# Broadcast rows of B and C for the state scan: regrouping of the two PSUM banks by pipeline step, with the tensor engine's waits, the bank indices and the vector engine's waits that follow

A Trainium2 kernel in raw Bass, reviewed for correctness before it was run.

## The reference

~~~python
import numpy as np
import jax
import jax.numpy as jnp
def _softmax(x, axis=-1):
    return jax.nn.softmax(x, axis=axis)
def _gelu(x):
    return jax.nn.gelu(x, approximate=True)
def _silu(x):
    return jax.nn.silu(x)
def _sigmoid(x):
    return jax.nn.sigmoid(x)
def _layernorm(x, axis=-1, eps=1e-05):
    m = jnp.mean(x, axis=axis, keepdims=True)
    v = jnp.var(x, axis=axis, keepdims=True)
    return (x - m) / jnp.sqrt(v + eps)
def _scatter_add(tgt, idx, src, axis=0):
    return tgt.at[idx].add(src)
def _segment_sum(src, seg, n):
    return jax.ops.segment_sum(src, seg, n)
kernel_name = 'mk_macaron_d1_jaxref_r4_6ff480'
def setup_inputs(seed: int=0):
    np.random.seed(seed)
    _w = jnp.asarray
    def _L0_attn_setup():
        import jax, jax.numpy as jnp
        import numpy as np
        B, L, D_INNER, D_STATE, DT_RANK = (4, 256, 512, 16, 128)
        key = jax.random.key(seed)
        ks = jax.random.split(key, 4)
        x = jax.random.normal(ks[0], (B, L, D_INNER), dtype=jnp.float32)
        W_x = jax.random.normal(ks[1], (DT_RANK + 2 * D_STATE, D_INNER), dtype=jnp.float32) * 0.02
        W_dt = jax.random.uniform(ks[2], (D_INNER, DT_RANK), dtype=jnp.float32, minval=-0.1, maxval=0.1)
        b_dt = jax.random.normal(ks[3], (D_INNER,), dtype=jnp.float32) * 0.02
        A_log = jnp.log(jnp.tile(jnp.arange(1, D_STATE + 1, dtype=jnp.float32)[None, :], (D_INNER, 1)))
        D_param = jnp.ones((D_INNER,), dtype=jnp.float32)
        return {'x': x, 'W_x': W_x, 'W_dt': W_dt, 'b_dt': b_dt, 'A_log': A_log, 'D_param': D_param}
    _L0_attn_in = _L0_attn_setup()
    def _L0_ffn_setup():
        import jax, jax.numpy as jnp
        import numpy as np
        EPS = 1e-08
        def _quantize(w):
            gamma = jnp.mean(jnp.abs(w))
            return jnp.clip(jnp.round(w / (gamma + EPS)), -1.0, 1.0)
        def _bitlinear(x, w):
            return jnp.matmul(x, _quantize(w).T)
        key = jax.random.key(seed)
        k1, k2, k3, k4 = jax.random.split(key, 4)
        d, h = (512, 1408)
        x = jax.random.normal(k1, (4, 512, d), dtype=jnp.float32)
        w1 = jax.random.normal(k2, (h, d), dtype=jnp.float32)
        w2 = jax.random.normal(k3, (h, d), dtype=jnp.float32)
        w3 = jax.random.normal(k4, (d, h), dtype=jnp.float32)
        return {'x': x, 'w1': w1, 'w2': w2, 'w3': w3}
    _L0_ffn_in = _L0_ffn_setup()
    _d = {'L0_attn_x': _L0_attn_in['x'], 'L0_attn_W_x': _L0_attn_in['W_x'], 'L0_attn_W_dt': _L0_attn_in['W_dt'], 'L0_attn_b_dt': _L0_attn_in['b_dt'], 'L0_attn_A_log': _L0_attn_in['A_log'], 'L0_attn_D_param': _L0_attn_in['D_param'], 'L0_ffn_w1': _L0_ffn_in['w1'], 'L0_ffn_w2': _L0_ffn_in['w2'], 'L0_ffn_w3': _L0_ffn_in['w3']}
    _x0 = _d['L0_attn_x']
    _d['L0_attn_x'] = jax.random.normal(jax.random.fold_in(jax.random.key(seed), 1), (1, 2048, 512), dtype=_x0.dtype)
    del _x0
    return _d
def reference(L0_attn_x, L0_attn_W_x, L0_attn_W_dt, L0_attn_b_dt, L0_attn_A_log, L0_attn_D_param, L0_ffn_w1, L0_ffn_w2, L0_ffn_w3):
    def _L0_attn_ref(x, W_x, W_dt, b_dt, A_log, D_param):
        import jax, jax.numpy as jnp
        import numpy as np
        B, L, D_INNER, D_STATE, DT_RANK = (4, 256, 512, 16, 128)
        Bn, Ln, Din = x.shape
        xz = jnp.einsum('bld,kd->blk', x, W_x)
        dt_raw = xz[..., :DT_RANK]
        b_ssm = xz[..., DT_RANK:DT_RANK + D_STATE]
        c_ssm = xz[..., DT_RANK + D_STATE:]
        dt = jax.nn.softplus(jnp.einsum('blr,dr->bld', dt_raw, W_dt) + b_dt)
        a = -jnp.exp(A_log)
        d_a = jnp.exp(dt[..., None] * a[None, None])
        dbx = dt[..., None] * b_ssm[:, :, None, :] * x[..., None]
        def step(h, inp):
            da_t, dbx_t, c_t = inp
            h = da_t * h + dbx_t
            y = jnp.einsum('bdn,bn->bd', h, c_t)
            return (h, y)
        h0 = jnp.zeros((Bn, Din, D_STATE), dtype=x.dtype)
        _, ys = jax.lax.scan(step, h0, (jnp.swapaxes(d_a, 0, 1), jnp.swapaxes(dbx, 0, 1), jnp.swapaxes(c_ssm, 0, 1)))
        y = jnp.swapaxes(ys, 0, 1)
        return y + x * D_param
    def _L0_ffn_ref(x, w1, w2, w3):
        import jax, jax.numpy as jnp
        import numpy as np
        EPS = 1e-08
        def _quantize(w):
            gamma = jnp.mean(jnp.abs(w))
            return jnp.clip(jnp.round(w / (gamma + EPS)), -1.0, 1.0)
        def _bitlinear(x, w):
            return jnp.matmul(x, _quantize(w).T)
        x1 = _bitlinear(x, w1)
        x2 = _bitlinear(x, w2)
        hidden = jax.nn.sigmoid(x1) * x2
        return _bitlinear(hidden, w3)
    x = L0_attn_x
    x = x + 0.5 * _L0_ffn_ref(_layernorm(x, axis=-1), L0_ffn_w1, L0_ffn_w2, L0_ffn_w3)
    x = x + _L0_attn_ref(_layernorm(x, axis=-1), L0_attn_W_x, L0_attn_W_dt, L0_attn_b_dt, L0_attn_A_log, L0_attn_D_param)
    x = x + 0.5 * _L0_ffn_ref(_layernorm(x, axis=-1), L0_ffn_w1, L0_ffn_w2, L0_ffn_w3)
    return x
_drawn_inputs = setup_inputs
def setup_inputs(seed=0):
    import zlib
    import numpy as np
    out = dict(_drawn_inputs(seed))
    spreads = {'L0_attn_D_param': (1.0, 0.6)}
    factors = {'L0_attn_W_x': 8.0, 'L0_attn_W_dt': 8.0, 'L0_attn_b_dt': 34.483, 'L0_attn_A_log': 8.0}
    for name, (base, spread) in spreads.items():
        noise = np.random.default_rng([zlib.crc32(name.encode()), seed]).standard_normal(out[name].shape)
        drawn = base * np.exp(spread * noise) if base else spread * noise
        out[name] = jnp.asarray(drawn.astype(out[name].dtype))
    for name, factor in factors.items():
        out[name] = (out[name] * factor).astype(out[name].dtype)
    return out
~~~

## The kernel before

This version deadlocked:

~~~text
DeadlockException: Deadlock detected!
simulate(): machine quiescent with 59 timeline(s) still parked — deadlock:
  core 0 I-4607: parked on SemWait { wait: SyncWait { sync_type: semaphore, id: 171, ant_name: Some("scan_done"), wait_mode: sem_ge_imm, wait_value: Some(6), wait_reg: None }, receive_overhead_ns: 8 }
  core 0 I-4608: parked on DeviceAcquire { device: Engine { engine: Activation, component: WAIT_STAGE }, role: OTHER, parts: DeviceParts { mask: 65535, mode: 0 } }
  core 0 I-4610: parked on DeviceAcquire { device: Engine { engine: Activation, component: WAIT_STAGE }, role: OTHER, parts: DeviceParts { mask: 65535, mode: 0 } }
  core 0 I-4611: parked on DeviceAcquire { device: Engine { engine: Activation, component: WAIT_STAGE }, role: OTHER, parts: DeviceParts { mask: 65535, mode: 0 } }
  core 0 I-4613: parked on DeviceAcquire { device: Engine { engine: Activation, component: WAIT_STAGE }, role: OTHER, parts: DeviceParts { mask: 65535, mode: 0 } }
  core 0 I-4615: parked on DeviceAcquire { device: Engine { engine: Activation, component: WAIT_STAGE }, role: OTHER, parts: DeviceParts { mask: 65535, mode: 0 } }
  core 0 I-4617: parked on DeviceAcquire { device: Engine { engine: Activation, component: WAIT_STAGE }, role: OTHER, parts: DeviceParts { mask: 65535, mode: 0 } }
  core 0 I-4619: parked on DeviceAcquire { device: Engine { engine: Activation, component: WAIT_STAGE }, role: OTHER, parts: DeviceParts { mask: 65535, mode: 0 } }
[cut]
~~~

~~~python
from contextlib import ExitStack
import concourse.bass as bass
from concourse import mybir
F32 = mybir.dt.float32
F16 = mybir.dt.float16
BF16 = mybir.dt.bfloat16
ALU = mybir.AluOpType
ACT = mybir.ActivationFunctionType
P = 128
T, D, H = 2048, 512, 1408
NS, RANK = 16, 128
KD, KH = D // P, H // P
TC = 256
NC = T // TC
BC = 2 * NS
BC3 = 3 * BC
LN_EPS, Q_EPS = 1e-5, 1e-8
X_SCALE = 32.0
HID_SCALE = 2 * X_SCALE
def macaron(nc, xT, w_xT, w_dtT, b_dt, a_log, d_param, w1T, w2T, w3T, outT):
    ctx = ExitStack()
    with ctx:
        ctx.enter_context(nc.allow_non_contiguous_dma(reason="small per-channel parameters"))
        def sb(name, shape, dt=F32):
            return ctx.enter_context(nc.sbuf_tensor(name, shape, dt))
        def pb(name, shape):
            return ctx.enter_context(nc.psum_tensor(name, shape, F32))
        def sem(name):
            return ctx.enter_context(nc.semaphore(name))
        q1 = sb("q1", [P, KD, H], F16)
        q2 = sb("q2", [P, KD, H], F16)
        q3 = sb("q3", [P, KH, D], F16)
        shared = sb("shared", [P, 3 * KD * H])
        w_raw = [shared[:, i * KD * H:(i + 1) * KD * H] for i in range(3)]
        h_all = shared[:, 0:NS * KD * TC].rearrange("p (n k t) -> p n k t", n=NS, k=KD)
        wx = sb("wx", [P, KD, RANK])
        wbc = sb("wbc", [P, KD, BC3])
        wdt = sb("wdt", [P, D])
        a_neg = sb("a_neg", [P, KD, NS])
        bdt = sb("bdt", [P, KD])
        dpar = sb("dpar", [P, KD])
        mean_w = sb("mean_w", [P, P])
        ones = sb("ones", [P, P])
        sel = sb("sel", [BC3, BC], BF16)
        part_sum = sb("part_sum", [P, 3, KD])
        thr = sb("thr", [P, 3, 2])
        gam = sb("gam", [P, 3])
        zero_eps = sb("zero_eps", [P, 2])
        x_in = sb("x_in", [P, KD, TC])
        x1 = sb("x1", [P, KD, TC])
        x1d = sb("x1d", [P, 2, KD, TC])
        xln = sb("xln", [P, KD, TC])
        x2 = sb("x2", [P, KD, TC])
        centred = sb("centred", [P, KD, TC])
        square = sb("square", [P, KD, TC])
        std = sb("std", [P, TC])
        rstd = sb("rstd", [P, TC])
        x_hi = sb("x_hi", [P, 2, KD, TC], F16)
        x_lo = sb("x_lo", [P, 2, KD, TC], F16)
        tanh = sb("tanh", [P, 2, TC])
        hid = sb("hid", [P, 3, TC])
        hid_hi = sb("hid_hi", [P, KH, TC], F16)
        hid_lo = sb("hid_lo", [P, KH, TC], F16)
        dt_raw = sb("dt_raw", [P, TC])
        dt = sb("dt", [P, 2, KD, TC])
        u = sb("u", [P, 2, KD, TC])
        bc_parts = sb("bc_parts", [BC3, 2, TC], BF16)
        bc_rest = sb("bc_rest", [BC3, TC])
        dbx = sb("dbx", [P, 2, KD, TC])
        prod = sb("prod", [P, 2, KD, TC])
        y = sb("y", [P, 2, KD, TC])
        sp_e, sp_l, sp_t = square, x1, centred
        decay = [pb(f"decay{i}", [P, 2, TC]) for i in range(2)]
        bc_row = [pb(f"bc_row{i}", [P, 2, TC]) for i in range(2)]
        up = [pb(f"up{i}", [P, 2, TC]) for i in range(2)]
        stat = pb("stat", [P, 2, TC])
        down = pb("down", [P, 2, TC])
        w_loaded = [[sem(f"w{m}_{q}_loaded") for q in range(KD)] for m in range(3)]
        params_loaded = sem("params_loaded")
        x_loaded, out_stored = sem("x_loaded"), sem("out_stored")
        consts_ready, sel_zeroed, sel_step = sem("consts_ready"), sem("sel_zeroed"), sem("sel_step")
        abs_summed, gamma_summed, thr_step = sem("abs_summed"), sem("gamma_summed"), sem("thr_step")
        below_ready, quantised = sem("below_ready"), sem("quantised")
        a_exp, a_ready = sem("a_exp"), sem("a_ready")
        ln_mean = [sem(f"ln{i}_mean") for i in range(3)]
        ln_centred = [sem(f"ln{i}_centred") for i in range(3)]
        ln_square = [sem(f"ln{i}_square") for i in range(3)]
        ln_var = [sem(f"ln{i}_var") for i in range(3)]
        ln_std = [sem(f"ln{i}_std") for i in range(3)]
        ln_rstd = [sem(f"ln{i}_rstd") for i in range(3)]
        ln_out = [sem(f"ln{i}_out") for i in range(3)]
        ln_hi = [sem("ffn1_in_hi"), None, sem("ffn2_in_hi")]
        ln_lo = [sem("ffn1_in_lo"), None, sem("ffn2_in_lo")]
        up_done, tanh_done, hid_done = sem("up_done"), sem("tanh_done"), sem("hid_done")
        hi_done, lo_done = sem("hid_hi_done"), sem("hid_lo_done")
        down_done, down_read = sem("down_done"), sem("down_read")
        xz_done, dt_raw_done, bc_step = sem("xz_done"), sem("dt_raw_done"), sem("bc_step")
        z_done, z_read = sem("z_done"), sem("z_read")
        sp_exp, sp_w, sp_ln, sp_pool = sem("sp_exp"), sem("sp_w"), sem("sp_ln"), sem("sp_pool")
        u_done, x1d_done = sem("u_done"), sem("x1d_done")
        bc_done, decay_done = sem("bc_row_done"), sem("decay_done")
        dbx_done, scan_done = sem("dbx_done"), sem("scan_done")
        prod_done, y_done, x2_done = sem("prod_done"), sem("y_done"), sem("x2_done")
        def ffn1_pass(chunk):
            return chunk if isinstance(chunk, int) and chunk < 2 else 2 * (chunk - 1)
        def ffn2_pass(chunk):
            return chunk + NC if isinstance(chunk, int) and chunk >= NC - 2 else 2 * chunk + 3
        UP1 = {0: [0, 1, 2], 1: [3, 4], 2: [5, 6], 3: [7, 8], 4: [9, 10]}
        DOWN1 = {5: [0], 6: [1]}
        UP2 = {7: [0, 1], 8: [2, 3], 9: [4, 5], 10: [6, 7], 11: [8, 9], 12: [10]}
        DOWN2 = {13: [0], 14: [1]}
        def first(c):
            return isinstance(c, int) and c == 0
        def last(c):
            return isinstance(c, int) and c == NC - 1
        def before_last(c):
            return isinstance(c, int) and c == NC - 2
        def scan_all(engine, scan_chunk):
            scan_chunk(0, 0)
            with engine.Fori(0, (NC - 4) // 2) as i:
                for j in range(2):
                    scan_chunk(2 * i + 1 + j, (1 + j) % 2)
            for c in range(NC - 3, NC):
                scan_chunk(c, c % 2)
        def slot3(h):
            return h % 3
        def bcast(row):
            return row.unsqueeze(1).to_broadcast([P, KD, TC])
        block = ctx.enter_context(nc.Block())
        @block.sync
        def _(sp):
            x_v = xT.rearrange("(k p) t -> p k t", p=P)
            out_v = outT.rearrange("(k p) t -> p k t", p=P)
            w_v = [w.rearrange("(k p) h -> p k h", p=P) for w in (w1T, w2T, w3T)]
            wx_v = w_xT.rearrange("(k p) r -> p k r", p=P)
            def load_x(c, tok):
                nc.sync.dma_start(x_in[:, :, :], x_v[:, :, tok]).then_inc(x_loaded, 16)
            def load_w(m):
                n_tiles = KD if m < 2 else KH
                width = H if m < 2 else D
                raw = w_raw[m].rearrange("p (k h) -> p k h", k=n_tiles)
                cuts = [n_tiles * q // KD for q in range(KD + 1)]
                for q in range(KD):
                    nc.sync.dma_start(raw[:, cuts[q]:cuts[q + 1], :],
                                      w_v[m][:, cuts[q]:cuts[q + 1], :]).then_inc(w_loaded[m][q], 16)
            load_x(0, slice(0, TC))
            load_w(0)
            load_w(1)
            load_w(2)
            nc.sync.dma_start(wx[:, :, :], wx_v[:, :, 0:RANK]).then_inc(params_loaded, 16)
            for r in range(3):
                nc.sync.dma_start(wbc[:, :, r * BC:(r + 1) * BC], wx_v[:, :, RANK:RANK + BC]).then_inc(params_loaded, 16)
            nc.sync.dma_start(wdt[:, :], w_dtT).then_inc(params_loaded, 16)
            nc.sync.dma_start(a_neg[:, :, :], a_log.rearrange("(k p) n -> p k n", p=P)).then_inc(params_loaded, 16)
            nc.sync.dma_start(bdt[:, :], b_dt.rearrange("(k p) -> p k", p=P)).then_inc(params_loaded, 16)
            nc.sync.dma_start(dpar[:, :], d_param.rearrange("(k p) -> p k", p=P)).then_inc(params_loaded, 16)
            sp.wait_ge(down_read, 2)
            load_x(1, slice(TC, 2 * TC))
            def scan_chunk(c, par):
                if not last(c) and not (isinstance(c, int) and c + 2 >= NC):
                    sp.wait_ge(down_read, 2 * ffn1_pass(c + 1) + 2)
                    load_x(c + 2, tokens(c + 2))
                if not first(c):
                    sp.wait_ge(down_read, 2 * ffn2_pass(c - 1) + 2)
                    store(c - 1)
            def tokens(c):
                return slice(c * TC, (c + 1) * TC) if isinstance(c, int) else bass.ds(c * TC, TC)
            def store(c):
                nc.sync.dma_start(out_v[:, :, tokens(c)], x2[:, :, :]).then_inc(out_stored, 16)
            scan_chunk(0, 0)
            with sp.Fori(1, NC - 2) as c:
                scan_chunk(c, None)
            scan_chunk(NC - 2, None)
            scan_chunk(NC - 1, None)
            sp.wait_ge(down_read, 2 * ffn2_pass(NC - 1) + 2)
            store(NC - 1)
            sp.wait_ge(out_stored, 16 * NC)
        @block.tensor
        def _(pe):
            def mm(out, lhsT, rhs, start, stop):
                return nc.tensor.matmul(out, lhsT, rhs, start=start, stop=stop)
            def ln_mean_of(i, count, src):
                for k in range(KD):
                    ins = mm(stat[:, 0, :], mean_w[:, :], src[:, k, :], k == 0, k == KD - 1)
                ins.then_inc(ln_mean[i], 1)
            def ln_var_of(i, count):
                pe.wait_ge(ln_square[i], count)
                for k in range(KD):
                    ins = mm(stat[:, 1, :], mean_w[:, :], square[:, k, :], k == 0, k == KD - 1)
                ins.then_inc(ln_var[i], 1)
            def ffn_up(f, odd, which, h):
                unit = KH * f + h
                bank = up[(odd + h) % 2]
                if not (isinstance(f, int) and unit < 2):
                    pe.wait_ge(hid_done, unit - 1)
                for j, q in enumerate((q1, q2)):
                    n = 0
                    for k in range(KD):
                        for part in (x_hi, x_lo):
                            ins = mm(bank[:, j, :], q[:, k, h * P:(h + 1) * P], part[:, which, k, :], n == 0, n == 2 * KD - 1)
                            n += 1
                ins.then_inc(up_done, 1)
            def ffn_down(f, pair):
                if not (isinstance(f, int) and f == 0 and pair == 0):
                    pe.wait_ge(down_read, 2 * f + pair)
                pe.wait_ge(hi_done, KH * f + KH)
                pe.wait_ge(lo_done, KH * f + KH)
                for j in range(2):
                    m = 2 * pair + j
                    n = 0
                    for h in range(KH):
                        for part in (hid_hi, hid_lo):
                            ins = mm(down[:, j, :], q3[:, h, m * P:(m + 1) * P], part[:, h, :], n == 0, n == 2 * KH - 1)
                            n += 1
                ins.then_inc(down_done, 1)
            def project_xz(c):
                pe.wait_ge(ln_out[1], c + 1)
                for k in range(KD):
                    mm(stat[:, 0, :], wx[:, k, :], xln[:, k, :], k == 0, k == KD - 1)
                pe.wait_ge(ln_std[1], c + 1)
                for k in range(KD):
                    ins = mm(stat[0:BC3, 1, :], wbc[:, k, :], xln[:, k, :], k == 0, k == KD - 1)
                ins.then_inc(xz_done, 1)
            def project_dt(c, pair):
                pe.wait_ge(dt_raw_done, c + 1)
                pe.wait_ge(bc_step, 5 * c + 2)
                if pair == 1:
                    pe.wait_ge(z_read, KD * c + 2)
                for j in range(2):
                    m = 2 * pair + j
                    ins = mm(stat[:, j, :], wdt[:, m * P:(m + 1) * P], dt_raw[:, :], True, True)
                ins.then_inc(z_done, 1)
            def bc_rows(c, n, par):
                g = NS * c + n
                pe.wait_ge(bc_step, 5 * c + 5)
                if not (isinstance(g, int) and g < 2):
                    pe.wait_ge(prod_done, g - 1)
                for j in range(2):
                    row = j * NS + n
                    ins = mm(bc_row[n % 2][:, j, :], sel[:, row:row + 1].to_broadcast([BC3, P]),
                             bc_parts[:, par, :], True, True)
                ins.then_inc(bc_done, 1)
            pe.wait_ge(consts_ready, 3)
            pe.wait_ge(x_loaded, 16)
            ln_mean_of(0, 1, x_in)
            ln_var_of(0, 1)
            pe.wait_ge(ln_std[0], 1)
            for m in range(3):
                pe.wait_ge(abs_summed, KD * (m + 1))
                if m:
                    pe.wait_ge(thr_step, 3 * m - 2)
                for q in range(KD):
                    ins = mm(stat[:, 0, m:m + 1], ones[:, :], part_sum[:, m, q:q + 1], q == 0, q == KD - 1)
                ins.then_inc(gamma_summed, 1)
            pe.wait_ge(quantised, 2)
            pe.wait_ge(ln_hi[0], 1)
            pe.wait_ge(ln_lo[0], 1)
            for h in range(KH):
                ffn_up(0, 0, 0, h)
            pe.wait_ge(quantised, 3)
            for pair in range(2):
                ffn_down(0, pair)
            pe.wait_ge(params_loaded, 16 * 8)
            pe.wait_ge(down_read, 2)
            pe.wait_ge(thr_step, 9)
            ln_mean_of(1, 1, x1)
            ln_var_of(1, 1)
            project_xz(0)
            for pair in range(2):
                project_dt(0, pair)
            bc_rows(0, 0, 0)
            pe.wait_ge(x_loaded, 32)
            pe.wait_ge(z_read, KD)
            ln_mean_of(0, 2, x_in)
            ln_var_of(0, 2)
            def scan_chunk(c, par):
                odd1 = 1 if first(c) else 0
                odd2 = 0 if last(c) else 1
                for s in range(NS):
                    if s < NS - 1:
                        bc_rows(c, s + 1, par)
                    elif not last(c):
                        bc_rows(c + 1, 0, 1 - par)
                    if not last(c):
                        if s == 0:
                            pe.wait_ge(ln_hi[0], c + 2)
                            pe.wait_ge(ln_lo[0], c + 2)
                        for h in UP1.get(s, ()):
                            ffn_up(ffn1_pass(c + 1), odd1, 0, h)
                        for pair in DOWN1.get(s, ()):
                            ffn_down(ffn1_pass(c + 1), pair)
                        if s == 7:
                            pe.wait_ge(down_read, 2 * ffn1_pass(c + 1) + 2)
                            if first(c):
                                pe.wait_ge(ln_std[0], 2)
                            else:
                                pe.wait_ge(ln_std[2], c)
                            ln_mean_of(1, c + 2, x1)
                        if s == 8:
                            ln_var_of(1, c + 2)
                        if s == 10:
                            project_xz(c + 1)
                            project_dt(c + 1, 0)
                        if s == 11:
                            project_dt(c + 1, 1)
                        if not before_last(c):
                            if s == 12:
                                pe.wait_ge(x_loaded, 16 * (c + 3))
                                pe.wait_ge(z_read, KD * (c + 2))
                                ln_mean_of(0, c + 3, x_in)
                            if s == 13:
                                ln_var_of(0, c + 3)
                    if not first(c):
                        if s == 1:
                            pe.wait_ge(x2_done, c)
                            if not last(c):
                                pe.wait_ge(ln_std[0], c + 2)
                            else:
                                pe.wait_ge(z_read, KD * NC)
                            ln_mean_of(2, c, x2)
                        if s == 3:
                            ln_var_of(2, c)
                        if s == 7:
                            pe.wait_ge(ln_hi[2], c)
                            pe.wait_ge(ln_lo[2], c)
                        for h in UP2.get(s, ()):
                            ffn_up(ffn2_pass(c - 1), odd2, 1, h)
                        for pair in DOWN2.get(s, ()):
                            ffn_down(ffn2_pass(c - 1), pair)
            scan_all(pe, scan_chunk)
            pe.wait_ge(x2_done, NC)
            ln_mean_of(2, NC, x2)
            ln_var_of(2, NC)
            pe.wait_ge(ln_hi[2], NC)
            pe.wait_ge(ln_lo[2], NC)
            for h in range(KH):
                ffn_up(ffn2_pass(NC - 1), 1, 1, h)
            for pair in range(2):
                ffn_down(ffn2_pass(NC - 1), pair)
        @block.scalar
        def _(act):
            def ln_square_of(i, count):
                act.wait_ge(ln_centred[i], count)
                nc.scalar.activation(square[:, :, :], centred[:, :, :], ACT.Square).then_inc(ln_square[i], 1)
            def ln_std_of(i, count):
                act.wait_ge(ln_var[i], count)
                s = 1.0 if i == 1 else 1.0 / X_SCALE
                e = 0 if i == 1 else 1
                nc.scalar.activation(std[:, :], stat[:, 1, :], ACT.Sqrt, scale=s * s,
                                     bias=zero_eps[:, e:e + 1]).then_inc(ln_std[i], 1)
            def ln_hi_of(i, count, f):
                act.wait_ge(ln_out[i], count)
                if f is not None:
                    act.wait_ge(up_done, KH * f + KH)
                which = 0 if i == 0 else 1
                nc.scalar.activation(x_hi[:, which, :, :], centred[:, :, :], ACT.Copy).then_inc(ln_hi[i], 1)
            def gate(f, odd, h):
                unit = KH * f + h
                act.wait_ge(up_done, unit + 1)
                nc.scalar.activation(tanh[:, (odd + h) % 2, :], up[(odd + h) % 2][:, 0, :], ACT.Tanh,
                                     scale=0.5 / X_SCALE).then_inc(tanh_done, 1)
            def hidden_hi(f, odd, h):
                unit = KH * f + h
                act.wait_ge(hid_done, unit + 1)
                if h == 0 and not (isinstance(f, int) and f == 0):
                    act.wait_ge(down_done, 2 * f)
                nc.scalar.activation(hid_hi[:, h, :], hid[:, slot3(h), :], ACT.Copy).then_inc(hi_done, 1)
            def read_dt_raw(c):
                act.wait_ge(xz_done, c + 1)
                nc.scalar.activation(dt_raw[:, :], stat[:, 0, :], ACT.Copy).then_inc(dt_raw_done, 1)
            def read_z(c, m, par):
                act.wait_ge(z_done, 2 * c + m // 2 + 1)
                nc.scalar.activation(sp_e[:, m, :], stat[:, m % 2, :], ACT.Abs, bias=bdt[:, m:m + 1])
                nc.scalar.activation(dt[:, par, m, :], stat[:, m % 2, :], ACT.Relu,
                                     bias=bdt[:, m:m + 1]).then_inc(z_read, 1)
            def softplus_logs(c):
                act.wait_ge(z_read, KD * (c + 1))
                nc.scalar.activation(sp_e[:, :, :], sp_e[:, :, :], ACT.Exp, scale=-1.0).then_inc(sp_exp, 1)
                act.wait_ge(sp_exp, c + 1)
                act.wait_ge(x1d_done, KD * (c + 1))
                nc.scalar.activation(sp_l[:, :, :], sp_e[:, :, :], ACT.Ln, bias=one[:, 0:1]).then_inc(sp_ln, 1)
            def decays(c, n, par):
                g = NS * c + n
                if n == 0:
                    act.wait_ge(u_done, c + 1)
                for k in range(KD):
                    if k % 2 == 0 and not (isinstance(g, int) and g == 0):
                        act.wait_ge(scan_done, KD * (g - 1) + k + 2)
                    ins = nc.scalar.activation(decay[k // 2][:, k % 2, :], dt[:, par, k, :], ACT.Exp,
                                               scale=a_neg[:, k, n:n + 1])
                    if k % 2:
                        ins.then_inc(decay_done, 1)
            one = ones
            act.wait_ge(consts_ready, 3)
            ln_square_of(0, 1)
            ln_std_of(0, 1)
            ln_hi_of(0, 1, None)
            for m in range(3):
                n_tiles = KD if m < 2 else KH
                width = H if m < 2 else D
                for q in range(KD):
                    lo, hi = n_tiles * q // KD * width, n_tiles * (q + 1) // KD * width
                    act.wait_ge(w_loaded[m][q], 16)
                    dump = (q1, q2, q3)[m][:, :, :].rearrange("p a b -> p (a b)")
                    nc.scalar.activation(dump[:, lo:hi], w_raw[m][:, lo:hi], ACT.Abs,
                                         accum_out=part_sum[:, m, q:q + 1]).then_inc(abs_summed, 1)
            act.wait_ge(params_loaded, 16 * 8)
            nc.scalar.activation(a_neg[:, :, :], a_neg[:, :, :], ACT.Exp).then_inc(a_exp, 1)
            act.wait_ge(a_exp, 1)
            nc.scalar.activation(a_neg[:, :, :], a_neg[:, :, :], ACT.Copy, scale=-1.0).then_inc(a_ready, 1)
            act.wait_ge(a_ready, 1)
            for h in range(KH):
                gate(0, 0, h)
                if h:
                    hidden_hi(0, 0, h - 1)
            hidden_hi(0, 0, KH - 1)
            ln_square_of(1, 1)
            ln_std_of(1, 1)
            read_dt_raw(0)
            for m in range(KD):
                read_z(0, m, 0)
            softplus_logs(0)
            decays(0, 0, 0)
            act.wait_ge(sp_pool, 3)
            ln_square_of(0, 2)
            ln_std_of(0, 2)
            ln_hi_of(0, 2, 0)
            def scan_chunk(c, par):
                odd1 = 1 if first(c) else 0
                odd2 = 0 if last(c) else 1
                f1 = None if last(c) else ffn1_pass(c + 1)
                f2 = None if first(c) else ffn2_pass(c - 1)
                for s in range(NS):
                    if s < NS - 1:
                        decays(c, s + 1, par)
                    elif not last(c):
                        decays(c + 1, 0, 1 - par)
                    if not last(c):
                        for h in UP1.get(s, ()):
                            gate(f1, odd1, h)
                            if h:
                                hidden_hi(f1, odd1, h - 1)
                        if s == 4:
                            hidden_hi(f1, odd1, KH - 1)
                        if s == 8:
                            ln_square_of(1, c + 2)
                        if s == 9:
                            ln_std_of(1, c + 2)
                        if s == 10:
                            read_dt_raw(c + 1)
                            read_z(c + 1, 0, 1 - par)
                            read_z(c + 1, 1, 1 - par)
                        if s == 11:
                            read_z(c + 1, 2, 1 - par)
                            read_z(c + 1, 3, 1 - par)
                            softplus_logs(c + 1)
                        if not before_last(c):
                            if s == 13:
                                act.wait_ge(sp_pool, 3 * (c + 2))
                                ln_square_of(0, c + 3)
                            if s == 14:
                                ln_std_of(0, c + 3)
                            if s == 15:
                                ln_hi_of(0, c + 3, ffn1_pass(c + 1))
                    if not first(c):
                        if s == 2:
                            ln_square_of(2, c)
                        if s == 3:
                            ln_std_of(2, c)
                        if s == 5:
                            prev = None if isinstance(c, int) and c == 1 else ffn2_pass(c - 2)
                            ln_hi_of(2, c, prev)
                        for h in UP2.get(s, ()):
                            gate(f2, odd2, h)
                            if h:
                                hidden_hi(f2, odd2, h - 1)
                        if s == 12:
                            hidden_hi(f2, odd2, KH - 1)
            scan_all(act, scan_chunk)
            ln_square_of(2, NC)
            ln_std_of(2, NC)
            ln_hi_of(2, NC, ffn2_pass(NC - 2))
            for h in range(KH):
                gate(ffn2_pass(NC - 1), 1, h)
                if h:
                    hidden_hi(ffn2_pass(NC - 1), 1, h - 1)
            hidden_hi(ffn2_pass(NC - 1), 1, KH - 1)
        @block.vector
        def _(dve):
            def centre(i, count, src):
                dve.wait_ge(ln_mean[i], count)
                nc.vector.tensor_tensor(centred[:, :, :], src[:, :, :], bcast(stat[:, 0, :]),
                                        ALU.subtract).then_inc(ln_centred[i], 1)
            def normalise(i, count, out):
                dve.wait_ge(ln_std[i], count)
                nc.vector.reciprocal(rstd[:, :], std[:, :]).then_inc(ln_rstd[i], 1)
                dve.wait_ge(ln_rstd[i], count)
                nc.vector.tensor_tensor(out[:, :, :], centred[:, :, :], bcast(rstd[:, :]), ALU.mult).then_inc(ln_out[i], 1)
            def hidden(f, odd, h):
                unit = KH * f + h
                dve.wait_ge(tanh_done, unit + 1)
                if not (isinstance(f, int) and unit < 3):
                    dve.wait_ge(hi_done, unit - (1 if h < 2 else 2))
                    dve.wait_ge(lo_done, unit - (1 if h < 2 else 2))
                nc.vector.scalar_tensor_tensor(out=hid[:, slot3(h), :], in0=tanh[:, (odd + h) % 2, :], scalar=1.0,
                                               in1=up[(odd + h) % 2][:, 1, :], op0=ALU.add, op1=ALU.mult).then_inc(hid_done, 1)
            def residual(f, pair, dst, src):
                dve.wait_ge(down_done, 2 * f + pair + 1)
                two = slice(2 * pair, 2 * pair + 2)
                nc.vector.scalar_tensor_tensor(out=dst[:, two, :], in0=down[:, :, :], scalar=0.5 / HID_SCALE,
                                               in1=src[:, two, :], op0=ALU.mult, op1=ALU.add).then_inc(down_read, 1)
            def split_bc(c, par):
                dve.wait_ge(dt_raw_done, c + 1)
                parts = bc_parts[:, par, :]
                if not (isinstance(c, int) and c < 2):
                    dve.wait_ge(bc_done, NS * (c - 1))
                nc.vector.tensor_copy(parts, stat[0:BC3, 1, :]).then_inc(bc_step, 1)
                dve.wait_ge(bc_step, 5 * c + 1)
                nc.vector.tensor_tensor(bc_rest[:, :], stat[0:BC3, 1, :], parts, ALU.subtract).then_inc(bc_step, 1)
                dve.wait_ge(bc_step, 5 * c + 2)
                nc.vector.tensor_copy(parts[BC:2 * BC], bc_rest[BC:2 * BC, :]).then_inc(bc_step, 1)
                nc.vector.tensor_copy(parts[2 * BC:BC3], bc_rest[2 * BC:BC3, :]).then_inc(bc_step, 1)
                dve.wait_ge(bc_step, 5 * c + 4)
                nc.vector.tensor_tensor(parts[2 * BC:BC3], bc_rest[2 * BC:BC3, :], parts[2 * BC:BC3],
                                        ALU.subtract).then_inc(bc_step, 1)
            def add_d(c, par, m):
                if m == 0 and not (isinstance(c, int) and c < 2):
                    dve.wait_ge(x2_done, c - 1)
                ins = nc.vector.scalar_tensor_tensor(out=x1d[:, par, m, :], in0=xln[:, m, :], scalar=dpar[:, m:m + 1],
                                                     in1=x1[:, m, :], op0=ALU.mult, op1=ALU.add)
                ins.then_inc(x1d_done, 1)
            def softplus_w(c):
                dve.wait_ge(sp_exp, c + 1)
                nc.vector.tensor_scalar(sp_t[:, :, :], sp_e[:, :, :], 1.0, -1.0, ALU.add, ALU.add).then_inc(sp_w, 1)
            def times_b(c, n, par):
                g = NS * c + n
                if n == 0:
                    dve.wait_ge(u_done, c + 1)
                dve.wait_ge(bc_done, g + 1)
                nc.vector.tensor_tensor(dbx[:, n % 2, :, :], u[:, par, :, :], bcast(bc_row[n % 2][:, 0, :]),
                                        ALU.mult).then_inc(dbx_done, 1)
            def scans(c, n):
                g = NS * c + n
                dve.wait_ge(dbx_done, g + 1)
                for k in range(KD):
                    if k % 2 == 0:
                        dve.wait_ge(decay_done, 2 * g + k // 2 + 1)
                    state = 0.0 if first(c) else h_all[:, n, k, TC - 1:TC]
                    nc.vector.tensor_tensor_scan(out=h_all[:, n, k, :], data0=decay[k // 2][:, k % 2, :],
                                                 data1=dbx[:, n % 2, k, :], initial=state,
                                                 op0=ALU.mult, op1=ALU.add).then_inc(scan_done, 1)
            def times_c(c, n, par):
                g = NS * c + n
                dve.wait_ge(scan_done, KD * (g + 1))
                if n == 0:
                    out = y[:, par, :, :]
                    if not (isinstance(c, int) and c < 2):
                        dve.wait_ge(x2_done, c - 1)
                else:
                    out = prod[:, n % 2, :, :]
                    if not (isinstance(g, int) and g < 3):
                        dve.wait_ge(y_done, (NS - 1) * c + n - 2)
                nc.vector.tensor_tensor(out, h_all[:, n, :, :], bcast(bc_row[n % 2][:, 1, :]), ALU.mult).then_inc(prod_done, 1)
            nc.vector.memset(mean_w[:, :], 1.0 / D).then_inc(consts_ready, 1)
            nc.vector.memset(ones[:, :], 1.0).then_inc(consts_ready, 1)
            nc.vector.memset(zero_eps[:, 0:1], LN_EPS)
            nc.vector.memset(zero_eps[:, 1:2], LN_EPS / (X_SCALE * X_SCALE)).then_inc(consts_ready, 1)
            centre(0, 1, x_in)
            normalise(0, 1, centred)
            for m in range(3):
                dve.wait_ge(gamma_summed, m + 1)
                nc.vector.tensor_scalar(gam[:, m:m + 1], stat[:, 0, m:m + 1], 1.0 / (D * H), Q_EPS, ALU.mult, ALU.add).then_inc(thr_step, 1)
                dve.wait_ge(thr_step, 3 * m + 1)
                nc.vector.tensor_scalar(thr[:, m, 0:1], gam[:, m:m + 1], 0.5, None, ALU.mult).then_inc(thr_step, 1)
                nc.vector.tensor_scalar(thr[:, m, 1:2], gam[:, m:m + 1], -0.5, None, ALU.mult).then_inc(thr_step, 1)
                dve.wait_ge(thr_step, 3 * m + 3)
                q = (q1, q2, q3)[m][:, :, :].rearrange("p a b -> p (a b)")
                nc.vector.tensor_scalar(q, w_raw[m], thr[:, m, 1:2], None, ALU.is_lt).then_inc(below_ready, 1)
                dve.wait_ge(below_ready, m + 1)
                nc.vector.scalar_tensor_tensor(out=q, in0=w_raw[m], scalar=thr[:, m, 0:1], in1=q,
                                               op0=ALU.is_gt, op1=ALU.subtract).then_inc(quantised, 1)
            for h in range(KH):
                hidden(0, 0, h)
            for pair in range(2):
                residual(0, pair, x1, x_in)
            centre(1, 1, x1)
            normalise(1, 1, xln)
            split_bc(0, 0)
            for m in range(KD):
                add_d(0, 0, m)
            softplus_w(0)
            times_b(0, 0, 0)
            dve.wait_ge(sp_pool, 3)
            centre(0, 2, x_in)
            normalise(0, 2, centred)
            def scan_chunk(c, par):
                odd1 = 1 if first(c) else 0
                odd2 = 0 if last(c) else 1
                f1 = None if last(c) else ffn1_pass(c + 1)
                f2 = None if first(c) else ffn2_pass(c - 1)
                for s in range(NS):
                    if s < NS - 1:
                        times_b(c, s + 1, par)
                    elif not last(c):
                        times_b(c + 1, 0, 1 - par)
                    scans(c, s)
                    if s > 0:
                        times_c(c, s - 1, par)
                    elif not first(c):
                        times_c(c - 1, NS - 1, 1 - par)
                    if not last(c):
                        for h in UP1.get(s, ()):
                            hidden(f1, odd1, h)
                        for pair in DOWN1.get(s - 1, ()):
                            residual(f1, pair, x1, x_in)
                        if s == 8:
                            centre(1, c + 2, x1)
                        if s == 9:
                            normalise(1, c + 2, xln)
                        if s == 10:
                            split_bc(c + 1, 1 - par)
                        if s == 11:
                            for m in range(KD):
                                add_d(c + 1, 1 - par, m)
                            softplus_w(c + 1)
                        if not before_last(c):
                            if s == 12:
                                dve.wait_ge(sp_pool, 3 * (c + 2))
                                centre(0, c + 3, x_in)
                            if s == 14:
                                normalise(0, c + 3, centred)
                    if not first(c):
                        if s == 2:
                            centre(2, c, x2)
                        if s == 4:
                            normalise(2, c, centred)
                        for h in UP2.get(s, ()):
                            hidden(f2, odd2, h)
                        if s - 1 in DOWN2:
                            for pair in DOWN2[s - 1]:
                                residual(f2, pair, x2, x2)
            scan_all(dve, scan_chunk)
            times_c(NC - 1, NS - 1, (NC - 1) % 2)
            centre(2, NC, x2)
            normalise(2, NC, centred)
            for h in range(KH):
                hidden(ffn2_pass(NC - 1), 1, h)
            for pair in range(2):
                residual(ffn2_pass(NC - 1), pair, x2, x2)
        @block.gpsimd
        def _(pool):
            def ln_lo_of(i, count, f):
                pool.wait_ge(ln_hi[i], count)
                which = 0 if i == 0 else 1
                nc.gpsimd.tensor_tensor(x_lo[:, which, :, :], centred[:, :, :], x_hi[:, which, :, :],
                                        ALU.subtract).then_inc(ln_lo[i], 1)
            def hidden_lo(f, h):
                unit = KH * f + h
                pool.wait_ge(hi_done, unit + 1)
                nc.gpsimd.tensor_tensor(hid_lo[:, h, :], hid[:, slot3(h), :], hid_hi[:, h, :], ALU.subtract).then_inc(lo_done, 1)
            def softplus(c, par):
                pool.wait_ge(sp_w, c + 1)
                nc.gpsimd.tensor_tensor(sp_t[:, :, :], sp_e[:, :, :], sp_t[:, :, :], ALU.subtract).then_inc(sp_pool, 1)
                pool.wait_ge(sp_pool, 3 * c + 1)
                pool.wait_ge(sp_ln, c + 1)
                nc.gpsimd.tensor_tensor(sp_t[:, :, :], sp_l[:, :, :], sp_t[:, :, :], ALU.add).then_inc(sp_pool, 1)
                pool.wait_ge(sp_pool, 3 * c + 2)
                nc.gpsimd.tensor_tensor(dt[:, par, :, :], dt[:, par, :, :], sp_t[:, :, :], ALU.add).then_inc(sp_pool, 1)
                pool.wait_ge(sp_pool, 3 * c + 3)
                nc.gpsimd.tensor_tensor(u[:, par, :, :], dt[:, par, :, :], xln[:, :, :], ALU.mult).then_inc(u_done, 1)
            def add_y(c, n, par):
                g = NS * c + n
                pool.wait_ge(prod_done, g + 1)
                if n > 1:
                    pool.wait_ge(y_done, (NS - 1) * c + n - 1)
                nc.gpsimd.tensor_tensor(y[:, par, :, :], y[:, par, :, :], prod[:, n % 2, :, :], ALU.add).then_inc(y_done, 1)
            def make_x2(c, par):
                pool.wait_ge(y_done, (NS - 1) * (c + 1))
                pool.wait_ge(x1d_done, KD * (c + 1))
                if not (isinstance(c, int) and c == 0):
                    pool.wait_ge(out_stored, 16 * c)
                nc.gpsimd.tensor_tensor(x2[:, :, :], x1d[:, par, :, :], y[:, par, :, :], ALU.add).then_inc(x2_done, 1)
            nc.gpsimd.memset(sel[:, :], 0.0).then_inc(sel_zeroed, 1)
            pool.wait_ge(sel_zeroed, 1)
            for r in range(3):
                nc.gpsimd.affine_select(out=sel[:, :], in_=sel[:, :], compare_op=ALU.not_equal, fill=1.0,
                                        base=-r * BC, pattern=[[-1, BC]], channel_multiplier=1).then_inc(sel_step, 1)
                pool.wait_ge(sel_step, r + 1)
            ln_lo_of(0, 1, None)
            for h in range(KH):
                hidden_lo(0, h)
            softplus(0, 0)
            ln_lo_of(0, 2, 0)
            def scan_chunk(c, par):
                f1 = None if last(c) else ffn1_pass(c + 1)
                f2 = None if first(c) else ffn2_pass(c - 1)
                for s in range(NS):
                    if s == 1 and not first(c):
                        make_x2(c - 1, 1 - par)
                    if s == 0 and not first(c):
                        add_y(c - 1, NS - 1, 1 - par)
                    if s >= 2:
                        add_y(c, s - 1, par)
                    if not last(c):
                        for h in UP1.get(s, ()):
                            hidden_lo(f1, h)
                        if s == 12:
                            softplus(c + 1, 1 - par)
                        if s == 15 and not before_last(c):
                            ln_lo_of(0, c + 3, None)
                    if not first(c):
                        if s == 5:
                            ln_lo_of(2, c, None)
                        for h in UP2.get(s, ()):
                            hidden_lo(f2, h)
            scan_all(pool, scan_chunk)
            add_y(NC - 1, NS - 1, (NC - 1) % 2)
            make_x2(NC - 1, (NC - 1) % 2)
            ln_lo_of(2, NC, None)
            for h in range(KH):
                hidden_lo(ffn2_pass(NC - 1), h)
def kernel(L0_attn_x, L0_attn_W_x, L0_attn_W_dt, L0_attn_b_dt, L0_attn_A_log, L0_attn_D_param,
           L0_ffn_w1, L0_ffn_w2, L0_ffn_w3):
    import numpy as np
    import concourse.bacc as bacc
    from concourse.bass_utils import run_bass_kernel_spmd
    def laid(a):
        return np.ascontiguousarray(a)
    arrays = {
        "xT": laid(np.asarray(L0_attn_x)[0].T),
        "w_xT": laid(np.asarray(L0_attn_W_x).T),
        "w_dtT": laid(np.asarray(L0_attn_W_dt).T),
        "b_dt": laid(L0_attn_b_dt),
        "a_log": laid(L0_attn_A_log),
        "d_param": laid(L0_attn_D_param),
        "w1T": laid(np.asarray(L0_ffn_w1).T),
        "w2T": laid(np.asarray(L0_ffn_w2).T),
        "w3T": laid(np.asarray(L0_ffn_w3).T),
    }
    nc = bacc.Bacc("TRN2", target_bir_lowering=False, num_devices=1)
    args = [nc.dram_tensor(name, a.shape, mybir.dt.from_np(a.dtype), kind="ExternalInput").ap()
            for name, a in arrays.items()]
    out = nc.dram_tensor("outT", (D, T), F32, kind="ExternalOutput").ap()
    macaron(nc, *args, out)
    r = run_bass_kernel_spmd(nc, [arrays], core_ids=[0])
    return laid(np.asarray(r.results[0]["outT"]).T).reshape(1, T, D)
~~~

## The change

The vector engine multiplies by B one state ahead of the scan and by C one state behind it, so a bank holding B and C of the same state could not be refilled in time, and the kernel stalled. Each `bc_row` bank now holds what one scan step consumes: B of state s+1 and C of state s-1. The tensor engine writes a step's bank one step ahead, waiting on `dbx_done` and `prod_done` for the bank's last readers. A single B row is spread before the loop and a single C row after it, and the bank parities and `bc_done` counts are shifted to match.

~~~diff
--- before.py
+++ after.py
@@ -229,17 +229,26 @@
                 for j in range(2):
                     m = 2 * pair + j
                     ins = mm(stat[:, j, :], wdt[:, m * P:(m + 1) * P], dt_raw[:, :], True, True)
                 ins.then_inc(z_done, 1)
-            def bc_rows(c, n, par):
-                g = NS * c + n
-                pe.wait_ge(bc_step, 5 * c + 5)
-                if not (isinstance(g, int) and g < 2):
-                    pe.wait_ge(prod_done, g - 1)
-                for j in range(2):
-                    row = j * NS + n
-                    ins = mm(bc_row[n % 2][:, j, :], sel[:, row:row + 1].to_broadcast([BC3, P]),
-                             bc_parts[:, par, :], True, True)
+            def spread(bank, j, row, par):
+                return mm(bc_row[bank][:, j, :], sel[:, row:row + 1].to_broadcast([BC3, P]), bc_parts[:, par, :], True, True)
+            def rows(c, s, par):
+                g = NS * c + s
+                if s == NS - 1 and not last(c):
+                    pe.wait_ge(bc_step, 5 * c + 10)
+                if not (isinstance(g, int) and g < 1):
+                    pe.wait_ge(dbx_done, g)
+                if not (isinstance(g, int) and g < 3):
+                    pe.wait_ge(prod_done, g - 2)
+                if s < NS - 1:
+                    ins = spread(s % 2, 0, s + 1, par)
+                elif not last(c):
+                    ins = spread(s % 2, 0, 0, 1 - par)
+                if s > 0:
+                    ins = spread(s % 2, 1, NS + s - 1, par)
+                elif not first(c):
+                    ins = spread(s % 2, 1, 2 * NS - 1, 1 - par)
                 ins.then_inc(bc_done, 1)
             pe.wait_ge(consts_ready, 3)
             pe.wait_ge(x_loaded, 16)
             ln_mean_of(0, 1, x_in)
@@ -267,9 +276,11 @@
             ln_var_of(1, 1)
             project_xz(0)
             for pair in range(2):
                 project_dt(0, pair)
-            bc_rows(0, 0, 0)
+            pe.wait_ge(bc_step, 5)
+            spread(1, 0, 0, 0).then_inc(bc_done, 1)
+            rows(0, 0, 0)
             pe.wait_ge(x_loaded, 32)
             pe.wait_ge(z_read, KD)
             ln_mean_of(0, 2, x_in)
             ln_var_of(0, 2)
@@ -277,11 +288,11 @@
                 odd1 = 1 if first(c) else 0
                 odd2 = 0 if last(c) else 1
                 for s in range(NS):
                     if s < NS - 1:
-                        bc_rows(c, s + 1, par)
+                        rows(c, s + 1, par)
                     elif not last(c):
-                        bc_rows(c + 1, 0, 1 - par)
+                        rows(c + 1, 0, 1 - par)
                     if not last(c):
                         if s == 0:
                             pe.wait_ge(ln_hi[0], c + 2)
                             pe.wait_ge(ln_lo[0], c + 2)
@@ -327,8 +338,11 @@
                             ffn_up(ffn2_pass(c - 1), odd2, 1, h)
                         for pair in DOWN2.get(s, ()):
                             ffn_down(ffn2_pass(c - 1), pair)
             scan_all(pe, scan_chunk)
+            pe.wait_ge(dbx_done, NS * NC)
+            pe.wait_ge(prod_done, NS * NC - 2)
+            spread(0, 1, 2 * NS - 1, (NC - 1) % 2).then_inc(bc_done, 1)
             pe.wait_ge(x2_done, NC)
             ln_mean_of(2, NC, x2)
             ln_var_of(2, NC)
             pe.wait_ge(ln_hi[2], NC)
@@ -512,9 +526,9 @@
             def split_bc(c, par):
                 dve.wait_ge(dt_raw_done, c + 1)
                 parts = bc_parts[:, par, :]
                 if not (isinstance(c, int) and c < 2):
-                    dve.wait_ge(bc_done, NS * (c - 1))
+                    dve.wait_ge(bc_done, NS * (c - 1) + 2)
                 nc.vector.tensor_copy(parts, stat[0:BC3, 1, :]).then_inc(bc_step, 1)
                 dve.wait_ge(bc_step, 5 * c + 1)
                 nc.vector.tensor_tensor(bc_rest[:, :], stat[0:BC3, 1, :], parts, ALU.subtract).then_inc(bc_step, 1)
                 dve.wait_ge(bc_step, 5 * c + 2)
@@ -536,9 +550,9 @@
                 g = NS * c + n
                 if n == 0:
                     dve.wait_ge(u_done, c + 1)
                 dve.wait_ge(bc_done, g + 1)
-                nc.vector.tensor_tensor(dbx[:, n % 2, :, :], u[:, par, :, :], bcast(bc_row[n % 2][:, 0, :]),
+                nc.vector.tensor_tensor(dbx[:, n % 2, :, :], u[:, par, :, :], bcast(bc_row[(n + 1) % 2][:, 0, :]),
                                         ALU.mult).then_inc(dbx_done, 1)
             def scans(c, n):
                 g = NS * c + n
                 dve.wait_ge(dbx_done, g + 1)
@@ -551,17 +565,18 @@
                                                  op0=ALU.mult, op1=ALU.add).then_inc(scan_done, 1)
             def times_c(c, n, par):
                 g = NS * c + n
                 dve.wait_ge(scan_done, KD * (g + 1))
+                dve.wait_ge(bc_done, g + 3)
                 if n == 0:
                     out = y[:, par, :, :]
                     if not (isinstance(c, int) and c < 2):
                         dve.wait_ge(x2_done, c - 1)
                 else:
                     out = prod[:, n % 2, :, :]
                     if not (isinstance(g, int) and g < 3):
                         dve.wait_ge(y_done, (NS - 1) * c + n - 2)
-                nc.vector.tensor_tensor(out, h_all[:, n, :, :], bcast(bc_row[n % 2][:, 1, :]), ALU.mult).then_inc(prod_done, 1)
+                nc.vector.tensor_tensor(out, h_all[:, n, :, :], bcast(bc_row[(n + 1) % 2][:, 1, :]), ALU.mult).then_inc(prod_done, 1)
             nc.vector.memset(mean_w[:, :], 1.0 / D).then_inc(consts_ready, 1)
             nc.vector.memset(ones[:, :], 1.0).then_inc(consts_ready, 1)
             nc.vector.memset(zero_eps[:, 0:1], LN_EPS)
             nc.vector.memset(zero_eps[:, 1:2], LN_EPS / (X_SCALE * X_SCALE)).then_inc(consts_ready, 1)
~~~

## The check

The check is the build for the chip, then a run in the instruction-level simulator with its race detector on. The run must end, and the outputs must be finite and agree with the reference within bounds. The ways it can end:

A. it passes
B. a data race: two accesses to the same memory (SBUF, PSUM or DRAM) that nothing orders, a PSUM bank conflict among them
C. a semaphore race: a wait that different increments can meet, or an increment or clear that is not ordered with a wait and can change what the wait sees
D. deadlock or hang: instructions wait on each other for ever, whether the build finds the cycle, the simulator stops, or the run times out
E. NaN or inf turns up in an output or on the way
F. wrong values: finite, but they differ from the reference by more than the check allows
G. a read of memory that was never written or still holds another tile's data, or an access out of bounds
H. the build refuses the kernel: no space, an operand or instruction that the hardware rules do not allow, or a check of the builder such as low-precision accumulation
I. the chip stops the program with an error

## The review, before the run

**The old stall.** `bc_rows(n=2)` waited for `prod_done` 1. That increment comes from `times_c(0,0)`, which DVE issues after `times_b(0,2)`, which needed `bc_rows(2)`. With the regrouping, `rows(g)` needs only DVE step g-2, and DVE step g needs `rows(g)`. That cycle is gone.

**Bank reuse.** `rows(g)` fills bank g%2.
- Its previous readers are `times_b(g-1)`, covered by `dbx_done >= g`, and `times_c(g-3)`, covered by `prod_done >= g-2`.
- Bank 1's first content (`spread(1, 0, 0, 0)`) is read by `times_b(0)`, and `rows(1)` waits `dbx_done >= 1`.
- Reads use `bc_row[(n + 1) % 2]`: state s+1 and state s-1 both land on s%2.
- No PE/DVE collision remains on these banks.

**`bc_done` counts.** The first spread gives 1, `rows(g)` gives g+2, and the tail gives 130.
- `times_b(g)` waits g+1, which is `rows(g-1)`.
- `times_c(g)` waits g+3, which is `rows(g+1)`. The last one needs 127+3 = 130.
- The tail waits `dbx_done` 128 and `prod_done` 126, both reachable. It stands before the `x2_done` wait, as it must.

**`bc_parts`.** Chunk c-1's row 31 is last read by `rows(c,0)`, at `bc_done` 16c+2. `split_bc(c+1)` waits exactly that. `rows(c,15)` waits `bc_step` 5c+10 before reading the next chunk's parts, which DVE produces at step 10.

**Rest of the schedule.** These were walked step by step with no cycle found:
- `up`, `down`, `stat` and `decay` reuse;
- the `hid` slots and `tanh` slots;
- the aliases `square`, `x1` and `centred`;
- `x_in` loads and `x2` stores;
- the loop's pass numbers and parities (c = 1..4, then 5, 6, 7).

**Numerics.** The three bf16 parts rebuild B and C closely, and the log1p correction is sound. The fp16 split values stay well below fp16 range. Large negative exponents go to 0.

**Least trusted: `prod` at the chunk boundary.** `times_c` writes `prod[:, n % 2]` after `dve.wait_ge(y_done, (NS - 1) * c + n - 2)`. State 0 goes to `y`, so the user of slot 1 before n=1 is n=15 of the previous chunk. Its reader `add_y(c-1, 15)` brings `y_done` to 15c, but n=1 waits only for 15c-1. The explicit wait is one short, so something else must order the pair.

- Chunks 1 to 6: DVE step 1 runs `hidden(f1, odd1, 3)`, which waits `lo_done >= 11f+1`. That increment is `hidden_lo(f1, 0)`, which Pool issues after `add_y(c-1, 15)` in step 0. The pair is ordered.
- Chunk 7: there is no FFN1, so that chain is absent. `times_c(7,1)` waits `y_done >= 104`, while `add_y(6,15)` is increment 105.
- Other waits of DVE before that write:
  - `x2_done >= 6` reaches only `make_x2(5)`.
  - `decay_done` comes from ACT, which has waited only on `scan_done` since chunk 6's `u_done`.
  - `bc_done >= g+3` means `rows(7,2)`. PE issues that at its step 1 before `pe.wait_ge(x2_done, c)`.

In the old layout, `times_b(7,3)` needed `bc_rows(7,3)`, issued at PE step 2 after the `x2_done >= 7` wait. That happened to order the two. Writing rows one step ahead removes this cover. DVE's write of `prod[:, 1]` and Pool's read of it in `add_y(6,15)` are then ordered by nothing.

By time the Pool add should finish well before the write, so values would likely be right. A detector that credits a wait with more increments than its threshold would miss the race. One that follows the stated count reports it.

Chances: A 29%, B 59%, C 2%, D 4%, E 1%, F 2%, G 1%, H 1%, I 1%.

Forecast: B

## The result

The version failed with a data race.

~~~text
RaceCondition: Single-core race (core 0)
WRITE(dbx) without proper synchronization with prior op READ(dbx) which is DVE instruction #94, but this WRITE is only synchronized with DVE instructions through #90.
Prior Instruction I-6497 : DVE TensorScalarPtr wait:S[decay_done]>=11 out=[dt.float32@shared_set+5120:[[16896, 128], [1, 256]]] in=[dt.float32@decay0_set:[[512, 128], [1, 256]], 0, dt.float32@dbx_set+1024:[[2048, 128], [1, 256]]] op0=AluOpType.mult reverse0=False op1=AluOpType.add reverse1=False apply_transpose=False is_tensor_scalar_addr=False is_scalar_tensor_tensor=True is_tensor_tensor_scan=True negate_second_output=False  update:S[scan_done]++1
Current Instruction I-6507 : DVE TensorTensor wait:S[bc_row_done]>=8 out=[dt.float32@dbx_set+1024:[[2048, 128], [1, 1024]]] in=[dt.float32@u_set:[[2048, 128], [1, 1024]], dt.float32@bc_row0_set:[[512, 128], [0, 4], [1, 256]]] op=AluOpType.mult  update:S[dbx_done]++1
~~~

## The repair

A later version passed the same check. Against the failing version:

~~~diff
--- before.py
+++ after.py
@@ -551,6 +551,8 @@
                 if n == 0:
                     dve.wait_ge(u_done, c + 1)
                 dve.wait_ge(bc_done, g + 1)
+                if not (isinstance(g, int) and g < 2):
+                    dve.wait_ge(scan_done, KD * (g - 1))
                 nc.vector.tensor_tensor(dbx[:, n % 2, :, :], u[:, par, :, :], bcast(bc_row[(n + 1) % 2][:, 0, :]),
                                         ALU.mult).then_inc(dbx_done, 1)
             def scans(c, n):
@@ -574,7 +576,7 @@
                 else:
                     out = prod[:, n % 2, :, :]
                     if not (isinstance(g, int) and g < 3):
-                        dve.wait_ge(y_done, (NS - 1) * c + n - 2)
+                        dve.wait_ge(y_done, (NS - 1) * c + max(n - 2, 0))
                 nc.vector.tensor_tensor(out, h_all[:, n, :, :], bcast(bc_row[(n + 1) % 2][:, 1, :]), ALU.mult).then_inc(prod_done, 1)
             nc.vector.memset(mean_w[:, :], 1.0 / D).then_inc(consts_ready, 1)
             nc.vector.memset(ones[:, :], 1.0).then_inc(consts_ready, 1)
@@ -614,11 +616,11 @@
                 f1 = None if last(c) else ffn1_pass(c + 1)
                 f2 = None if first(c) else ffn2_pass(c - 1)
                 for s in range(NS):
+                    scans(c, s)
                     if s < NS - 1:
                         times_b(c, s + 1, par)
                     elif not last(c):
                         times_b(c + 1, 0, 1 - par)
-                    scans(c, s)
                     if s > 0:
                         times_c(c, s - 1, par)
                     elif not first(c):
~~~

## Which parts matter

Each of these was run through the same check:

- the repair without its part at lines 554 to 554 (from `nc.vector.tensor_tensor(dbx[:, n % 2, :, :], u[:, par, :, :], bcast(bc`) of the failing version: passed the check
- only the part of the repair at lines 554 to 554 (from `nc.vector.tensor_tensor(dbx[:, n % 2, :, :], u[:, par, :, :], bcast(bc`) of the failing version: failed with a data race ("RaceCondition: Single-core race (core 0) / WRITE(prod) without proper synchronization with prior op READ(prod) which is Pool instruction #320, but this WRITE is only synchronized with Pool instructions through #319. / Prior Instruction I-9847 :  PL TensorTensor wait:S[y_done]>=104 out=[dt.float32@y_set:[[2048, 128], [1, 1024]]] in=[dt.float32@y_set:[[2048, 128], [1, 1024]], dt.float32@prod_set+1024:[[2048, 128], [1, 1024]]] op=AluOpType.add  update:S[y_done]++1")
- only the part of the repair at lines 617 to 617 (from `if s < NS - 1:`) of the failing version: failed with a data race ("RaceCondition: Single-core race (core 0) / WRITE(shared) without proper synchronization with prior op WRITE(shared) which is DVE instruction #53, but this WRITE is only synchronized with DVE instructions through #51. / Prior Instruction I-6393 : DVE TensorScalarPtr wait:S[decay_done]>=1 out=[dt.float32@shared_set:[[16896, 128], [1, 256]]] in=[dt.float32@decay0_set:[[512, 128], [1, 256]], 0, dt.float32@dbx_set:[[2048, 128], [1, 256]]] op0=AluOpType.mult reverse0=False op1=AluOpType.add reverse1=False apply_transpose=False is_tensor_scalar_addr=False is_sc")
- only the part of the repair at lines 621 to 621 (from `scans(c, s)`) of the failing version: deadlocked ("DeadlockException: Deadlock detected! / simulate(): machine quiescent with 54 timeline(s) still parked — deadlock: /   core 0 I-4602: parked on SemWait { wait: SyncWait { sync_type: semaphore, id: 171, ant_name: Some("scan_done"), wait_mode: sem_ge_imm, wait_value: Some(2), wait_reg: None }, receive_overhead_ns: 8 }")
- the repair without its part at lines 577 to 577 (from `dve.wait_ge(y_done, (NS - 1) * c + n - 2)`) of the failing version: failed with a data race ("RaceCondition: Single-core race (core 0) / WRITE(prod) without proper synchronization with prior op READ(prod) which is Pool instruction #320, but this WRITE is only synchronized with Pool instructions through #319. / Prior Instruction I-9847 :  PL TensorTensor wait:S[y_done]>=104 out=[dt.float32@y_set:[[2048, 128], [1, 1024]]] in=[dt.float32@y_set:[[2048, 128], [1, 1024]], dt.float32@prod_set+1024:[[2048, 128], [1, 1024]]] op=AluOpType.add  update:S[y_done]++1")
- the repair without its part at lines 617 to 617 (from `if s < NS - 1:`) of the failing version: deadlocked ("DeadlockException: Deadlock detected! / simulate(): machine quiescent with 54 timeline(s) still parked — deadlock: /   core 0 I-4602: parked on SemWait { wait: SyncWait { sync_type: semaphore, id: 171, ant_name: Some("scan_done"), wait_mode: sem_ge_imm, wait_value: Some(2), wait_reg: None }, receive_overhead_ns: 8 }")

## Why

The fault that stopped the run is the reuse of `dbx`. `times_b(c, n)` writes `dbx[:, n % 2, :, :]`, whose last readers are the four scans of step g-2, with g = `NS * c + n`. Its only waits are `u_done` (n = 0) and `dve.wait_ge(bc_done, g + 1)`. Neither names those scans, so their order rested on side effects of other waits.

**Which trip.** The prior instruction waits `decay_done` >= 11 = 2g + 1 and writes at 5120 = 5 × 1024, so it is `scans(0, 5)` with k = 0. The current one waits `bc_row_done` >= 8 = g + 1, so it is `times_b(0, 7)`, issued at DVE step 6. Both use slot 1.

**The numbers.** DVE issues 52 instructions before `scan_all`: 4 memsets, 3 for the first norm, 15 for quantising, 11 `hidden`, 2 `residual`, 3, 5, 4, 1, 1 and 3.
- Steps 0 to 4 have eight each: step 0 is #53–60, step 4 is #85–92, with `times_c(0, 3)` at #90.
- Step 5 is #93 `times_b(0, 6)`, #94–97 `scans(0, 5)` and #98 `times_c(0, 4)`.
- `times_b(0, 7)` is #99.
- `bc_done` 8 comes from `rows(0, 6)`, which waited `prod_done` >= 4, that is #90. `times_c(0, 4)` waits `scan_done` >= 20, that is #89.

So DVE knows its work through #90 while #94 still counts as open, exactly as the message says.

**Why not earlier.** In steps 0 to 4, `hidden` waits `tanh_done` from a `gate` that ACT issues after `decays(0, s + 1)`. That decay has waited for all scans of step s. Step 5 of chunk 0 has no `hidden`, so the cover ends there.

**What the change did.** The old `bc_rows` waited `prod_done` >= g - 1, so `bc_done` g + 1 implied `times_c(g-2)` and with it `scans(g-2)`. That also closed the old deadlock cycle, since `times_b(g)` stands before `times_c(g-2)` in DVE's code. The new `rows(g-1)` waits `prod_done` >= g - 3 and `dbx_done` >= g - 1, and neither reaches `scans(g-2)`. Breaking the cycle also removed the order on `dbx`.

**The repair.** There are two cures for `dbx`.
- The new wait `scan_done` >= `KD * (g - 1)` states the order directly. Alone it moves the run on to another race.
- Issuing `scans(c, s)` before `times_b(c, s + 1)` is the other. `scans(s)` waits `decay_done` 2g + 2, and ACT's second pair of `decays` first waited `scan_done` >= 4g, that is, all of `scans(s-1)`. Without the new wait the repair still passes, so in the full repair that wait is redundant.

The moved line counts only as a pair. The insertion alone runs each scan twice, and the deletion alone leaves no scans; those failures say nothing about this fault.

The `y_done` line cures a second, independent race, hidden behind the first. `add_y(6, 15)` waits `y_done` >= 104 (90 + 14), reads `prod` slot 1 and makes increment 105. `times_c(7, 1)` waited for 15 × 7 - 1 = 104. `max(n - 2, 0)` makes it 105. The repair without this line fails there, so it is needed. Both cures put the write behind real semaphore waits and do not merely silence the check.

The wait together with the `y_done` line, without the move, was not run. The printed text does not show the writer of the `prod` race; `times_c(7, 1)` follows from the code.

## On a chip

No run on a chip is shown. For `dbx`, the skill's PSUM page makes the queue strict FIFO, and the stale data that its VectorE page measures between two instructions is for a read after a write, which one intervening instruction removes; here it is a write after a read with `times_c(0, 4)` between, so harm looks unlikely but is not excluded. The `prod` race is between GpSimd and VectorE, which the code leaves to timing, so a late Pool add could read overwritten products.

## The review in hindsight

The letter was right, and the place it trusted least is a real fault. Its numbers (`y_done >= 104` against increment 105, chunk 7 only) agree with the message of the run that had only the `times_b` wait. It was not the first failure, though.

The review missed `dbx`. Under "Rest of the schedule" it lists `up`, `down`, `stat`, `decay`, the `hid` and `tanh` slots and the aliases, "walked step by step with no cycle found". `dbx` is not in that list, and a search for cycles does not show that a reused slot is ordered. Under "Bank reuse" it checked the readers of `bc_row` but not what else the old `prod_done` >= g - 1 wait had been ordering.

The code would have shown it. `times_b` writes two slots with no wait on `scan_done`. Tracing `bc_done` g + 1 through `rows(g-1)` gives `prod_done` >= g - 3 and `dbx_done` >= g - 1, neither of which reaches `scans(g-2)`. The review used this very method for `prod`, asking which unrelated wait supplied the missing order and in which chunk it is absent. Applied to `dbx`, it finds `hidden` as the cover and step 5 of chunk 0 as the first step without it.

## What to carry to other kernels

When a wait is loosened to break a deadlock, list every buffer the old wait ordered through other engines, not only the one it names, and find the order of each again. A two-slot buffer written and read by compute instructions of the same engine still needs a semaphore path, or an explicit drain, from the last read to the next write for this race detector. Where the path runs through unrelated work, look for the step or last chunk where that work is absent. After one race is cured, expect that another may have been hidden behind it.
